# A change to a kernel

A Trainium2 kernel in raw Bass. Each change is traced through the code before it is run; then its result is given, and at the end why.

## The inputs

From the reference program:

~~~python
kernel_name = 'mk_gnn_resnorm_d2_gnn_r8_558a12'
~~~

The reference program's inputs, by name, type and shape:

~~~text
x: float32 [6250, 64]
src: int32 [200000]
dst: int32 [200000]
edge_type_50: int32 [200000]
L0_gnn_relation_emb: float32 [50, 64]
L0_gnn_fc_w: float32 [64, 128]
L0_gnn_fc_b: float32 [64]
L1_gnn_initial_weight: float32 [64, 64]
L1_gnn_w_ih: float32 [12288, 4096]
L1_gnn_w_hh: float32 [12288, 4096]
L1_gnn_b_ih: float32 [12288]
L1_gnn_b_hh: float32 [12288]
~~~

## The kernel

This version passes the check below. Parts that the changes do not touch are left out, as marked.

~~~python
from contextlib import ExitStack
import concourse.bass as bass
from concourse import mybir
ALU = mybir.AluOpType
ACT = mybir.ActivationFunctionType
AX = mybir.AxisListType.X
F32 = mybir.dt.float32
BF16 = mybir.dt.bfloat16
I32 = mybir.dt.int32
P = 128
NODES = 125
BIG = float(2.0 ** 100)
# ... lines 13 to 17 left out
KT = 4
GE = KT * P
def ds(start, n):
    return bass.ds(start, n)
def loop(eng, lo, hi, step=1):
    return eng.bass.Fori(lo, hi, step, engines=(eng.engine,), hint_back_edge=True)
def wait(eng, sem, value):
    if isinstance(value, int) and value <= 0:
        return
    eng.wait_ge(sem, value)
def wait_tick(eng, tick, sem, value):
    if isinstance(value, int) and value <= 0:
        return
    eng.wait_ge(sem, value)
    eng.sem_inc(tick, 1)
class Chain:
    def __init__(self, eng, sem, tick=None):
        self.eng, self.sem, self.tick, self.base, self.n = eng, sem, tick, 0, 0
    def __call__(self, ins):
        self.n += 1
        ins.then_inc(self.sem, 1)
        self.eng.wait_ge(self.sem, self.base + self.n)
    def mark(self, ins):
        self.n += 1
        ins.then_inc(self.sem, 1)
    def sync(self):
        self.eng.wait_ge(self.sem, self.base + self.n)
    def loop(self, hi, step, per, body):
        assert hi % step == 0
        before = self.base + self.n
        with loop(self.eng, 0, hi - step + 1, step) as i0:
            self.base, self.n = i0 * per + before, 0
            body(i0, step)
            self.eng.sem_inc(self.tick, 1)
            assert self.n == per * step, (self.n, per)
        self.base, self.n = before + hi * per, 0
# ... lines 54 to 65 stand in the diff
LAGS = (0, 1, 2, 3, 4, 5, 6, 7, 8)
LAG = LAGS[-1]
UNROLL = 8
LO_AHEAD = 4
def pipelined(eng, n, body, table=None, top=0, link=None, each=1):
    def steps(i0, count, flags):
        number = blocks_from(eng, table, i0, count, top, each) if table is not None else None
        for u in range(count):
            body(i0 + u, u, flags(u), (lambda field, u=u: number(u, field)))
    steps(0, UNROLL, lambda u: tuple(u >= lag for lag in LAGS))
    before = link.base + link.n if link else 0
    with loop(eng, UNROLL, n - UNROLL + 1, UNROLL) as i0:
        if link:
            link.base, link.n = (i0 - UNROLL) * PER_GROUP + before, 0
        steps(i0, UNROLL, lambda u: (True,) * len(LAGS))
        assert not link or link.n == PER_GROUP * UNROLL, link.n
    if link:
        link.base, link.n = (n - UNROLL) * PER_GROUP + before, 0
    steps(n, LAG, lambda u: tuple(u < lag for lag in LAGS))
PER_GROUP = 3
def gnn_kernel(nc, x, src, dst, typ, relT, fc_w, fc_b, w_ih, w_hh, h_col, h_mat, b_ih, b_hh, out):
    N, C = x.shape
    E = src.shape[0]
    R = relT.shape[1]
    NB = N // NODES
    assert NB * NODES == N and NODES <= P and NB % 10 == 0 and NB <= 62
    PS = 125
    ES = E // PS
    assert PS * ES == E
    SORT = 2048
    BODY = ES // 512 * 512
# ... lines 97 to 102 left out
    OCTS = -(-(ES + (RUN - 1) * NB) // RUN)
# ... lines 104 to 109 left out
    MIN_ROUNDS = -(-(-(-E // GE)) // UNROLL)
    NGD = -(-(-(-E // GE)) // 8) * 8
    GP = NGD // 4
    GLAST = E // GE
    TD = NGD * KT
    W = 128
# ... lines 116 to 137 left out
    GW, GW_B = 2, 3
    GN = NG // 4
# ... lines 140 to 142 left out
    TW = C + 1 + R
    MAX_NEAR = -(-NB // GW)
    NBW = MAX_NEAR * GW_B
# ... lines 146 to 155 left out
    with ExitStack() as ctx:
# ... lines 157 to 198 left out
        tick = sem("tick")
# ... lines 200 to 207 left out
        class Project:
            def __init__(self, ph, tag, src, rhs, k, cols, ready, turned=None, ps=None):
                self.src, self.rhs, self.k, self.cols, self.ready = src, rhs, k, cols, ready
                self.turned = turned or ph.enter_context(nc.sbuf_tensor(f"turned_{tag}", [P, 2, 4, P], F32))
                self.ps_e, self.ps_a = ps or (ph.enter_context(nc.psum_tensor(f"ps_{n}_{tag}", [P, 2, 4, P], F32)) for n in "ea")
                self.turned_rdy, self.copied, self.made, self.taken = (
                    ph.enter_context(nc.semaphore(f"{n}_{tag}")) for n in ("turned_rdy", "copied", "made", "taken"))
            def product(self, pe, i):
# ... lines 216 to 218 left out
                for b in range(lo, hi):
                    mm = pe.matmul(self.ps_a[:, i % 2, b - lo, 0:self.cols], lhsT=self.turned[0:self.k, i % 2, b - lo, :],
                                   rhs=self.rhs[0:self.k, 0:self.cols], start=True, stop=True)
                mm.then_inc(self.made, 1)
            def step(self, pe, i):
                if i < len(cuts4):
# ... lines 225 to 227 left out
                    for b in range(lo, hi):
                        mm = pe.transpose(self.ps_e[0:self.k, i % 2, b - lo, :], self.src[:, b, 0:self.k], ident_f[:])
                    mm.then_inc(self.turned_rdy, 1)
# ... lines 231 to 235 left out
            def scalar(self, act, take=None, then={}):
                for i, (lo, hi) in enumerate(cuts4):
# ... lines 238 to 241 left out
                    act.activation(self.turned[0:self.k, i % 2, 0:hi - lo, :], self.ps_e[0:self.k, i % 2, 0:hi - lo, :],
                                   ACT.Copy).then_inc(self.copied, 1)
# ... lines 244 to 247 left out
            def take(self, eng, take, i):
                lo, hi = cuts4[i]
                eng.wait_ge(self.made, i + 1)
                take(lo, hi, self.ps_a[:, i % 2, 0:hi - lo, 0:self.cols]).then_inc(self.taken, 1)
        class Tables:
            def __init__(self, ph, hop, rows_rdy, a_all=None, turned=None, ps=None):
# ... lines 254 to 256 left out
                self.tab_rdy, self.tab_st = (ph.enter_context(nc.semaphore(f"{n}_{hop}")) for n in ("tab_rdy", "tab_st"))
            def tensor(self, pe):
                self.project.tensor(pe)
            def scalar(self, act, then={}):
                self.project.scalar(act, lambda lo, hi, ps: act.activation(self.a_all[:, lo:hi, :], ps, ACT.Copy), then)
# ... lines 262 to 277 left out
        with ExitStack() as ph:
# ... lines 279 to 364 left out
            ps_t = ps1("ps_t", [P, 2, 512])
# ... lines 366 to 370 left out
            tables = Tables(ph, 0, rows_rdy, a_all, a_turned, (ps_t[:].rearrange("p i (b q) -> p i b q", b=4), ps_a))
# ... lines 372 to 377 left out
            dtick1 = tick
# ... lines 379 to 384 left out
            no_oct, field, picked_j = (arena[:, 2 * SORT + i * OCTS:2 * SORT + (i + 1) * OCTS] for i in range(3))
# ... lines 386 to 402 left out
            def _(sp):
# ... lines 404 to 438 left out
            def _(pool):
# ... lines 440 to 451 left out
                def scatter(j, words):
# ... lines 453 to 456 left out
                    pool.indirect_dma_start(
                        out=rec_all, out_offset=bass.IndirectOffsetOnAxis(ap=row_all[:, j:j + 1], axis=0),
                        in_=words, in_offset=None).then_inc(scattered[h], 16)
# ... lines 460 to 473 left out
            def _(act):
                act.wait_ge(idx_ld, 48)
                act.activation(idx_i[:, 1, :], idx_i[:, 1, :], ACT.Copy, bias=float(DST_LEAD)).then_inc(dst_up, 1)
# ... lines 477 to 481 left out
                def evacuate(r):
                    act.wait_ge(piece_used, (r + 1) * KC)
                    wait(act, gate_st[r % 2], r // 2 * 64)
                    for j in range(4):
                        act.activation(gate_row[32 * j:32 * j + 1, r % 2, :], ps_gate[32 * j:32 * j + 1, r % 2, :], ACT.Copy
# ... lines 487 to 506 left out
            def _(pe):
                def piece(n):
# ... lines 509 to 512 left out
                    for j in range(4):
                        mm = pe.matmul(ps_gate[32 * j:32 * j + 1, r % 2, :], lhsT=h_sb[:, pc:pc + 1],
                                       rhs=ring[:, n % RING, j, :], start=(pc == 0), stop=(pc == KC - 1),
                                       skip_group_check=True)
                    mm.then_inc(piece_used, 1)
                def count(i):
                    pe.wait_ge(hot_rdy, i + 1)
                    for j in range(BATCH):
                        mm = pe.matmul(ps_deg[:, 0:NB], lhsT=lo_hot[:, i % 2, j, :], rhs=hi_hot[:, i % 2, j, 0:NB],
                                       start=(i == 0 and j == 0), stop=(i == batches - 1 and j == BATCH - 1),
                                       skip_group_check=True)
                    mm.then_inc(hot_used, 1)
                pe.wait_ge(const_rdy, 1)
                pe.wait_ge(h_ld, 16)
                for n in range(PIECES):
# ... lines 528 to 538 left out
                    if n == TURN_AT:
                        for i in range(8):
# ... lines 541 to 543 left out
                            for k in range(KT):
                                mm = pe.transpose(ps_t[:, i % 2, k * GP:(k + 1) * GP],
                                                  (grp_f, grp_hi)[v][:, c, k * P:(k + 1) * P], ident_f[0:GP, 0:GP])
                            mm.then_inc(tp_rdy, 1)
                    if n == LIM_AT:
                        pe.wait_ge(tp_used, 8)
                        pe.wait_ge(lim_rdy, 1)
                        for c in range(4):
                            pe.transpose(ps_t[:, 0, c * GP:(c + 1) * GP], lowest[:, c:c + 1].broadcast_to([GP, P]),
                                         ident_f[0:GP, 0:GP])
                        pe.transpose(ps_t[:, 1, 0:GP], span[:].broadcast_to([GP, P]), ident_f[0:GP, 0:GP]
# ... lines 555 to 562 left out
            def _(dve):
# ... lines 564 to 575 left out
                dve.sem_inc(blk_rdy, 1)
# ... lines 577 to 601 left out
                dve.sem_inc(const_rdy, 1)
# ... lines 603 to 605 left out
                at = 0
                for n, w in ((OCTS, RUN), (NB, 4), (NB, 2), (NB, 1)):
                    link.mark(dve.tensor_scalar(spare_row[:, at:at + n], iota_f[:, 0:n], float(w), spare_at[:], ALU.mult, ALU.add))
                    link.sync()
                    link(dve.tensor_scalar(spare_at[:], spare_at[:], float(w * n), None, ALU.add))
                    at += n
# ... lines 612 to 631 left out
                dve.sem_inc(cnt_rdy, 1)
# ... lines 633 to 680 left out
                dve.sem_inc(run_rdy, 1)
                oct_words = sort_a[:, 0:RUN * OCTS].rearrange("p (j w) -> p j w", w=RUN)
                link(dve.tensor_scalar(field, oct_words[:, :, RUN - 1], 13, 2 ** 13 - 1, ALU.logical_shift_right, ALU.bitwise_and))
                link(dve.scalar_tensor_tensor(out=field, in0=field, scalar=-(2.0 ** 13 - 1), in1=field,
                                              op0=ALU.add, op1=ALU.mult))
                link(dve.tensor_scalar(no_oct, field, 0.0, None, ALU.is_equal))
                for c in range(len(CUTS) - 1):
# ... lines 688 to 701 left out
                    dve.sem_inc(row_rdy, 1)
                dve.wait_ge(grp_ld, 160)
                link(dve.tensor_copy(grp_f, grp_dst))
                dve.sem_inc(grp_rdy, 1)
                link(dve.tensor_copy(grp_hi, grp_src))
                dve.sem_inc(grp_rdy, 1)
                for i in range(8):
                    v, q = i // 4, i % 4
                    dve.wait_ge(tp_rdy, i + 1)
                    dve.tensor_copy((dst_t, src_cols)[v][:, q * GP:(q + 1) * GP, :],
                                    ps_t[:, i % 2, 0:KT * GP].rearrange("p (k g) -> p g k", k=KT)).then_inc(tp_used, 1)
# ... lines 713 to 722 left out
                dve.sem_inc(lim_rdy, 1)
# ... lines 724 to 740 left out
                link.mark(dve.tensor_copy(win_f[:], ps_t[:, 0, 0:NGD]))
                link.mark(dve.tensor_copy(window0[:], ps_t[:, 0, 0:NGD]))
                link(dve.tensor_reduce(sw_f[:], ps_t[:, 1, 0:GP], AX, ALU.max))
# ... lines 744 to 750 left out
                dve.sem_inc(rows_rdy, 2)
# ... lines 752 to 782 left out
                for at in (2.0, 4.0, 6.0):
                    link(dve.tensor_scalar(left_i[:], left_two, at, None, ALU.is_equal))
                    link(dve.copy_predicated(rest_one[:].bitcast(I32), left_i[:], rest[:, :, int(at)].bitcast(I32)))
# ... lines 786 to 788 left out
                dve.sem_inc(row_rdy, 1)
                def hots(i, s):
                    wait(dve, hot_used, i - 1)
                    t = i * BATCH
                    dve.tensor_tensor(lo_hot[:, s], iota_b[:, 0:P].unsqueeze(1).broadcast_to([P, BATCH, P]),
                                      lo_t[:, ds(t, BATCH)].unsqueeze(2).broadcast_to([P, BATCH, P]), ALU.is_equal)
                    dve.tensor_tensor(hi_hot[:, s], iota_b[:, 0:64].unsqueeze(1).broadcast_to([P, BATCH, 64]),
                                      hi_t[:, ds(t, BATCH)].unsqueeze(2).broadcast_to([P, BATCH, 64]), ALU.is_equal
# ... lines 797 to 803 left out
                link(dve.tensor_scalar(sw_f[:], end_group[:, NB - 1:NB], float(UNROLL - 1), None, ALU.add))
# ... lines 805 to 888 left out
        zero_t = sb("zero_t", [P, P], BF16)
# ... lines 890 to 898 left out
        with ExitStack() as ph:
# ... lines 900 to 922 left out
            NR = NEAR_COLS * P
# ... lines 924 to 927 left out
            at = T1 + 5 * NR
            near_rows = arena.bitcast(BF16)[0:GN, 2 * at:2 * at + 4 * GW * P].rearrange("p (c w e) -> p c w e", c=4, w=GW)
            at += 2 * GW * P
            assert at <= ARENA
# ... lines 932 to 936 left out
            ps_tile = ph.enter_context(nc.psum_tensor("ps_tile", [P, 2, 4 * P], F32))
            ps_first = ph.enter_context(nc.psum_tensor("ps_first", [P, 3, 512], F32))
            ps_block = ph.enter_context(nc.psum_tensor("ps_block", [P, 512], F32))
# ... lines 940 to 944 left out
            def _(sp):
# ... lines 946 to 955 left out
            def _(pool):
                pool.memset(tab[:, NB:NBW, :], 0.0).then_inc(const_rdy, 1)
                for c in range(NEAR_COLS):
                    pool.indirect_dma_start(
                        out=near_rec[:, c, :], out_offset=None, in_=rec_tile,
                        in_offset=bass.IndirectOffsetOnAxis(ap=tile_at[0:GN, CHUNKS + c:CHUNKS + c + 1], axis=0)).then_inc(near_ld, 16)
                for c in range(CHUNKS):
                    pool.indirect_dma_start(
                        out=by_tile[:, c, :], out_offset=None, in_=rec_tile,
                        in_offset=bass.IndirectOffsetOnAxis(ap=tile_at[:, c:c + 1], axis=0)).then_inc(rec_ld, 16)
# ... lines 966 to 969 left out
            def _(pe):
                for c in range(4):
                    mm = pe.transpose(ps_block[:, c * GN:(c + 1) * GN], block4[:, c:c + 1].broadcast_to([GN, P]),
                                      ident_f[0:GN, 0:GN])
                mm.then_inc(turned_rdy, 1)
                pe.wait_ge(rec_ld, CHUNKS * 16)
                for r in range(TURNS):
                    wait(pe, fields_rdy, r - 1)
                    for c in range(4 * r, min(4 * r + 4, CHUNKS)):
                        mm = pe.transpose(ps_tile[:, r % 2, c % 4 * P:(c % 4 + 1) * P], by_tile[:, c, :].bitcast(F32), ident_f[:])
                    mm.then_inc(turned_rdy, 1)
# ... lines 981 to 987 left out
            def _(dve):
# ... lines 989 to 1023 left out
                dve.sem_inc(to_turn, 1)
# ... lines 1025 to 1029 left out
                dve.sem_inc(to_store, 1)
# ... lines 1031 to 1040 left out
                link.mark(dve.memset(zero_t[:], 0.0))
# ... lines 1042 to 1085 left out
                dve.sem_inc(to_store, 1)
                def behind(table, lag, each):
                    return table[0:1, BLOCK_LEAD - lag:BLOCK_LEAD - lag + NG + 8].rearrange("p (j t) -> p j t", t=each)[:, :, 0]
                for words, each, fields in (
                        (pe_words, 1, (behind(group_first, 1, 1), behind(group_block, 2, 1), behind(first_b, 1, 1))),
                        (act_words, 4, tuple(behind(group_block, lag, 4) for lag in (8, 7, 6, 5)))):
                    n = (NG + 8) // each
                    for f in range(len(fields) - 1):
                        link(dve.scalar_tensor_tensor(out=(words if f + 2 == len(fields) else words_i)[:, 0:n],
# ... lines 1095 to 1108 left out
            def _(act):
# ... lines 1110 to 1139 left out
        for hop in range(2):
            with ExitStack() as ph:
                def sbh(name, shape, dt=F32):
                    return ph.enter_context(nc.sbuf_tensor(f"{name}_{hop}", shape, dt))
                def psh(name, shape, dt=F32):
                    return ph.enter_context(nc.psum_tensor(f"{name}_{hop}", shape, dt))
                def semh(name):
                    return ph.enter_context(nc.semaphore(f"{name}_{hop}"))
                if hop:
                    with ExitStack() as st:
# ... lines 1150 to 1154 left out
                        at = 0
                        listed = arena[:, at:at + LIST_COLS].rearrange("p (c e) -> p c e", c=LC)
                        at += LIST_COLS
                        blk_i, blk_f, blk_in, rel_t, dst_far, no_edge = (
                            (arena if j == 0 else arena.bitcast(F32))[:, at + j * LIST_COLS:at + (j + 1) * LIST_COLS]
                            .rearrange("p (c e) -> p c e", c=LC) for j in range(6))
                        assert at + 6 * LIST_COLS <= ARENA
# ... lines 1162 to 1169 left out
                        ps_rel = st.enter_context(nc.psum_tensor("ps_rel", [P, 2, 4, P], F32))
                        ps_reach = st.enter_context(nc.psum_tensor("ps_reach", [P, 512], F32))
                        with nc.Block() as block:
                            @block.gpsimd
                            def _(pool):
                                for c in range(LC):
                                    pool.indirect_dma_start(
                                        out=listed[:, c, :], out_offset=None, in_=rec_tile,
                                        in_offset=bass.IndirectOffsetOnAxis(ap=list_tile[:, c:c + 1], axis=0)).then_inc(list_ld, 16)
                            @block.tensor
                            def _(pe):
                                tables.tensor(pe)
                                pe.wait_ge(to_turn, 2)
                                for r in range(-(-LC // 4)):
                                    for c in range(r * 4, min(r * 4 + 4, LC)):
                                        mm = pe.transpose(ps_rel[:, r % 2, c % 4, :], rel_t[:, c, :], ident_f[:])
                                    mm.then_inc(turned_rdy, 1)
# ... lines 1187 to 1189 left out
                            def _(act):
# ... lines 1191 to 1193 left out
                            def _(dve):
                                link = Chain(dve, dvt)
                                for n, (lo, hi) in enumerate(halves):
                                    finish(dve, link, n + 1, lo, hi)
                                    dve.sem_inc(rows_rdy, 1)
# ... lines 1199 to 1207 left out
                                dve.sem_inc(to_store, 1)
# ... lines 1209 to 1223 left out
                                dve.sem_inc(to_store, 1)
# ... lines 1225 to 1232 left out
                                    link.mark(dve.tensor_copy(list_rel[:, r * 4:r * 4 + n, :], ps_rel[:, r % 2, 0:n, :]))
                                dve.wait_ge(turned_rdy, LIST_AT + -(-LC // 4) + 1)
                                link(dve.tensor_reduce(sweeps_f[:, 1:2], ps_reach[:, 0:P].rearrange("p (a n) -> p a n", a=1), AX, ALU.max))
                                link(dve.tensor_scalar(sweeps_f[:, 1:2], sweeps_f[:, 1:2], 0.0, None, ALU.max))
                                link(dve.tensor_scalar(sweeps_i[:], sweeps_f[:, 1:2], 2.0 ** 14 / WIN, 64.0, ALU.mult, ALU.add))
                                link(dve.tensor_scalar(sweeps_i[:], sweeps_i[:], 14, None, ALU.logical_shift_right))
                                link(dve.tensor_copy(sweeps_f[:, 1:2], sweeps_i[:]))
                                link(dve.tensor_scalar(sweeps_f[:, 1:2], sweeps_f[:, 1:2], 1.0, None, ALU.add))
                                link(dve.tensor_tensor(n_sweeps[:], sweeps_f[:, 0:1], sweeps_f[:, 1:2], ALU.max))
                            @block.sync
                            def _(sp):
                                sp.wait_ge(to_store, 3)
                                sp.dma_start(list_lo_d.rearrange("(c p) e -> p c e", p=P), lo_b[:]).then_inc(list_st, 16)
                                sp.wait_ge(to_store, 4)
                                for j, v in enumerate((list_blk, first_i)):
                                    sp.dma_start(list_tab_d[j].rearrange("(c p) -> p c", p=P), v[:], allow_slow_non_contiguous=True
                                                 ).then_inc(list_st, 16)
                                tables.sync(sp)
                                sp.wait_ge(list_st, 96)
                stage_idx = sbh("stage_idx", [P, 2, 16], I32)
                rows = sbh("rows", [P, 8, KT, W])
                heads = arena.bitcast(BF16)[:, 0:8 * sum(HEAD)].rearrange("p (b e) -> p b e", b=8)
                lo_wide, code_wide = heads[:, :, 0:HEAD[0]], heads[:, :, HEAD[0]:]
                hot_t = sbh("hot_t", [P, 2, KT, 2, P], BF16)
                hot_near = sbh("hot_near", [P, 2, GW + GW_B, P])
                lower = sbh("lower", [P, 4, GE], BF16)
                x_sum = sbh("x_sum", [P, KT, R])
                s_raw = sbh("s_raw", [P, 2, KT])
                score = sbh("score", [P, 2, KT])
                masked, prob_t, prob = (sbh(n, [P, 2, GE]) for n in ("masked", "prob_t", "prob"))
                m_old = sbh("m_old", [P, 4])
# ... lines 1264 to 1274 stand in the diff
                     "prob_rdy", "summed", "added", "near_rdy", "gathered", "kept", "dvh"))
                lo_in = [semh(f"lo_in{i}") for i in range(2)]
                assert MAX_NEAR < 64
                dtick = tick
                landed = [semh(f"landed{i}") for i in range(8)]
                staged = [semh(f"staged{h}") for h in range(2)]
                def live(eng):
                    return eng.value_load(n_extra[0:1, 0:1], min_val=0, max_val=NG // UNROLL - MIN_ROUNDS) + MIN_ROUNDS
                def sweeps_of(eng):
                    return eng.value_load(n_near[0:1, 0:1], min_val=1, max_val=MAX_NEAR)
                def rows_in(g, u):
                    return (g - u) * 16 + (u - u % 2) * 16 + 32
                with nc.Block() as block:
                    @block.sync
                    def _(sp):
                        def half(it, h):
                            for g in range(4):
                                wait_tick(sp, tick, landed[h * 4 + g], it * ((KT - NEAR) * 16))
                            sp.dma_start(stage_idx[:, h, :], dst_e[:, ds((it * 8 + h * 4) * KT, 16)]).then_inc(staged[h], 16)
                        def head_rows(g, u):
                            wait_tick(sp, tick, lo_in[u % 2], rows_in(g, u) - 32)
                            wait_tick(sp, tick, lower_rdy, g - 7)
                            wait_tick(sp, tick, hot_t_rdy, g - 7)
                            n = (GW + GW_B) * P
                            sp.dma_start(lo_wide[:, u % 8], lo_d[ds(g, 1), :].broadcast_to([P, HEAD[0]])).then_inc(lo_in[u % 2], 16)
                            sp.dma_start(code_wide[:, u % 8, 0:n], code_d[ds(g, 1), 0:n].broadcast_to([P, n])
                                         ).then_inc(lo_in[u % 2], 16)
                        def round_of(it, last=False):
                            for u in range(8):
                                if not last or u + LO_AHEAD < 8:
                                    head_rows(it * 8 + u + LO_AHEAD, u + LO_AHEAD)
# ... lines 1306 to 1310 left out
                        for g in range(LO_AHEAD):
                            head_rows(g, g)
                        round_of(0)
                        with loop(sp, 1, rounds - 1) as it:
                            round_of(it)
                        round_of(rounds - 1, last=True)
                    @block.gpsimd
                    def _(pool):
                        def half(it, h):
                            g0 = it * 8 + h * 4
                            wait_tick(pool, tick, summed, g0 - 7)
                            wait_tick(pool, tick, staged[h], it * 16 + 16)
                            for g in range(4):
                                if g:
                                    wait_tick(pool, tick, summed, g0 + g - 7)
                                for k in range(NEAR, KT):
                                    if k == NEAR:
                                        wait_tick(pool, tick, p_turned, g0 + g - 6)
                                    else:
                                        wait_tick(pool, tick, x_rdy, g0 + g - 1)
                                    j = g * KT + k
                                    pool.indirect_dma_start(
                                        out=rows[:, h * 4 + g, k, :], out_offset=None, in_=tab_d[hop],
                                        in_offset=bass.IndirectOffsetOnAxis(ap=stage_idx[:, h, j:j + 1], axis=0)
                                    ).then_inc(landed[h * 4 + g], 16)
                        pool_n = live(pool)
                        for h in range(2):
                            half(0, h)
                        with loop(pool, 1, pool_n) as it:
                            for h in range(2):
                                half(it, h)
# ... lines 1342 to 1352 stand in the diff
                                pe.wait_ge(near_rdy, sweeps * g + (w + 1))
                                for k, at0, width, at in parts:
                                    at = pe.snap(pe.bass.s_assert_within(
# ... lines 1356 to 1362 stand in the diff
                        def spread(g, p):
                            wait(pe, score_rdy, g + 1)
                            wait(pe, masked_rdy, g - 1)
                            for k in range(KT):
                                mm = pe.transpose(ps_s[:, p, k * P:(k + 1) * P],
                                                  score[:, p, k:k + 1].broadcast_to([P, P]), ident_f[:])
                            mm.then_inc(s_spread, 1)
                        def turn_prob(g, p):
                            wait(pe, exp_rdy, g + 1)
                            wait(pe, prob_rdy, g)
                            for k in range(KT):
                                mm = pe.transpose(ps_p[:, k * P:(k + 1) * P], prob_t[:, p, k * P:(k + 1) * P],
                                                  ident_f[:])
# ... lines 1376 to 1382 stand in the diff
                                for j in range(3):
                                    mm = pe.matmul(ps_x[:, p, k * R:(k + 1) * R], lhsT=hot_t[:, p, k, 0, :],
                                              rhs=a_split[:, ds(bb, 1), j, :].rearrange("p a r -> p (a r)"),
                                              start=False, stop=(j == 2))
                            mm.then_inc(x_rdy, 1)
                        def sums(g, p, u):
                            wait(pe, landed[u], (g - u) * ((KT - NEAR) * 2) + (KT - NEAR) * 16)
                            wait(pe, prob_rdy, g + 1)
                            wait(pe, added, g - 1)
                            for k in range(KT):
                                mm = pe.matmul(ps_g[:, p, 0:C + 1], lhsT=prob[:, p, k * P:(k + 1) * P],
                                               rhs=rows[:, u, k, 0:C + 1], start=(k == 0), stop=(k == KT - 1))
                            mm.then_inc(summed, 1)
# ... lines 1396 to 1401 stand in the diff
                                sums(i - 7, (u - 7) % 2, (u - 7) % 8)
                            if stages[6]:
                                turn_prob(i - 6, u % 2)
                            if stages[1]:
                                gather(i - 1, (u - 1) % 8, (u - 1) % 2, number(0), number(2))
                        pe.sem_inc(gathered, 2)
                        pipelined(pe, live(pe) * UNROLL, body, pe_words, NB - 1)
                    @block.scalar
                    def _(act):
                        def body(i, u, stages, number):
                            z = stages[1]
                            if stages[6]:
                                g, q = i - 6, u % 2
                                wait(act, p_turned, g + 1)
                                wait(act, summed, g - 1)
                                act.activation(prob[:, q, :], ps_p[:], ACT.Copy).then_inc(prob_rdy, 1)
                            if stages[5]:
                                g, q = i - 5, (u - 5) % 2
                                wait(act, masked_rdy, g + 1)
                                wait(act, p_turned, g - 1)
                                act.activation(prob_t[:, q, :], masked[:, q, :], ACT.Exp, bias=m_new[:, q:q + 1], scale=-1.0)
                                wait(act, added, g - 3)
                                act.activation(alpha[:, (u - 5) % 4:(u - 5) % 4 + 1], m_old[:, (u - 5) % 4:(u - 5) % 4 + 1], ACT.Exp,
                                               bias=m_new[:, q:q + 1], scale=-1.0).then_inc(exp_rdy, 1)
                            if stages[8]:
                                wait(act, added, i - 7)
                                wait(act, kept, i - 1)
                                stored = act.activation(acc[:, ds(number(0), 1), :].rearrange("p a c -> p (a c)"),
                                                        block_sum[:, u % 2, :], ACT.Copy)
                                if not z:
                                    stored.then_inc(kept, 1)
                            if z:
# ... lines 1434 to 1440 stand in the diff
                                act.activation(lower[:, (u - 1) % 4, :].rearrange("p (k e) -> p k e", k=KT),
                                               lo_wide[:, (u - 1) % 8].rearrange("p (k s e) -> p k s e", k=KT, s=2)[:, :, 0, :],
                                               ACT.Abs, bias=far_bias[:], scale=BIG).then_inc(lower_rdy, 1)
                        act_sweeps = sweeps_of(act)
                        pipelined(act, live(act) * UNROLL, body, act_words, NB - 1, each=4)
                    @block.vector
                    def _(dve):
                        link = Chain(dve, dvh)
                        sweeps = sweeps_of(dve)
                        past = dve.snap(((sweeps + 62) >> 6) + 1)
                        link.mark(dve.memset(m_new[:], -NO_SCORE))
                        link.mark(dve.memset(block_sum[:], 0.0))
                        link.sync()
                        dve.sem_inc(dtick, 1)
                        def body(i, u, stages, _):
                            steady = all(stages)
                            if stages[3]:
                                g, q, v = i - 3, (u - 3) % 2, (u - 3) % 8
                                if not steady:
                                    wait(dve, kept, g + 1)
                                wait(dve, landed[v], (g - v) * ((KT - NEAR) * 2) + (KT - NEAR) * 16)
                                wait(dve, x_rdy, g + 1)
                                link.mark(dve.tensor_tensor(x_sum[:], ps_x[:, q, 0:KT * R].rearrange("p (k r) -> p k r", k=KT),
                                                            rows[:, v, :, SC:SC + R], ALU.add))
                                sum_at = link.base + link.n
                            if stages[5]:
                                g, p, r = i - 5, (u - 5) % 2, (u - 5) % 4
                                if not steady:
                                    wait(dve, exp_rdy, g - 1)
                                    wait(dve, lower_rdy, g + 1)
                                    link.sync()
                                wait(dve, s_spread, g + 1)
                                dve.sem_inc(dtick, 1)
                                dve.tensor_tensor_reduce(masked[:, p, :], lower[:, (u - 5) % 4, :],
                                                         ps_s[:, p, :], 1.0, m_old[:, r:r + 1],
                                                         ALU.add, ALU.min, m_new[:, p:p + 1]).then_inc(masked_rdy, 1)
                            if stages[3]:
                                dve.wait_ge(link.sem, sum_at)
                                dve.sem_inc(dtick, 1)
                                link.mark(dve.tensor_reduce(s_raw[:, q, :], x_sum[:], AX, ALU.min))
                            if stages[4]:
# ... lines 1482 to 1484 left out
                                wait(dve, masked_rdy, g)
                                link.mark(dve.tensor_tensor(m_old[:, r:r + 1], m_new[:, 1 - p:2 - p], m_cap[:, ds(g, 1)], ALU.max))
                            if stages[1]:
# ... lines 1488 to 1493 left out
                            if stages[3]:
# ... lines 1495 to 1498 left out
                                dve.scalar_tensor_tensor(out=score[:, q, :], in0=s_raw[:, q, :], scalar=0.2,
                                                         in1=s_raw[:, q, :], op0=ALU.mult, op1=ALU.min
                                                         ).then_inc(score_rdy, 1)
                            if stages[0]:
                                wait(dve, lo_in[u % 2], rows_in(i, u))
                                dve.sem_inc(dtick, 1)
                                with dve.bass.Fori(0, sweeps, 1, engines=(dve.engine,)) as t:
                                    dve.wait_ge(gathered, sweeps * i + (t + past))
                                    n = GW + GW_B
                                    dve.tensor_scalar(hot_near[:, u % 2, 0:n].rearrange("p b e -> p (b e)"), code_wide[:, u % 8, 0:n * P],
                                                      node_code[:, ds(t, 1)], None, ALU.is_equal).then_inc(near_rdy, 1)
                            if stages[7]:
# ... lines 1511 to 1513 left out
                                wait(dve, kept, i - 1)
                                dve.sem_inc(dtick, 1)
                                dve.scalar_tensor_tensor(out=block_sum[:, q, :], in0=block_sum[:, 1 - q, :],
                                                         scalar=alpha[:, (u - 7) % 4:(u - 7) % 4 + 1],
                                                         in1=ps_g[:, q, 0:C + 1], op0=ALU.mult, op1=ALU.add
                                                         ).then_inc(added, 1)
                        n = live(dve) * UNROLL
                        pipelined(dve, n, body, link=link)
                        dve.wait_ge(added, n)
                        dve.sem_inc(dtick, 1)
        with ExitStack() as ph:
# ... lines 1525 to 1539 left out
            rows = tab[:, NB:NBW].rearrange("p b w -> p (b w)").bitcast(BF16)[:, 0:4 * KT * 3 * C].rearrange("p (g k j c) -> p g k j c", g=4, k=KT, j=3)
# ... lines 1541 to 1570 left out
            with ExitStack() as st:
                x_rdy, parts_rdy, y_st, dvy = map(seml, ("x_rdy", "parts_rdy", "y_st", "dvy"))
                times_w = Project(st, "y", x0, weight, C, C, x_rdy)
                with nc.Block() as block:
                    @block.vector
                    def _(dve):
# ... lines 1577 to 1590 left out
                        for n, (lo, hi) in enumerate(halves):
# ... lines 1592 to 1595 left out
                            dve.sem_inc(x_rdy, 1)
# ... lines 1597 to 1611 left out
                    def _(act):
# ... lines 1613 to 1617 left out
                    def _(pe):
                        times_w.tensor(pe)
                    @block.sync
                    def _(sp):
# ... lines 1622 to 1632 left out
            (near_rdy, summed, tick, dvl, fin_rdy, out_st, hot_rdy, gathered, got_rdy, win_rdy, spread_out,
# ... lines 1634 to 1644 left out
            with nc.Block() as block:
                @block.sync
                def _(sp):
                    sweeps = sp.value_load(n_sweeps[0:1, 0:1], min_val=1, max_val=NB // 2 + 1)
                    def list_rows(w, it, m):
                        n = w * LG + it * LG_IT + m
                        wait_tick(sp, tick, hot_rdy, n + 1)
                        sp.dma_start(list_lo[:, m % 3, :], list_lo_d.rearrange("(g k) e -> g (k e)", k=KT)[ds(it * LG_IT + m, 1), :]
                                     .broadcast_to([P, GE])).then_inc(lo_in[m % 3], 16)
                    with loop(sp, 0, sweeps) as w:
                        with loop(sp, 0, ITS) as it:
                            for h in range(2):
                                wait_tick(sp, tick, summed, w * NP + it * 8 + (h * 4 - 4 + AHEAD))
                                sp.dma_start(stage_idx[:, h, :], src_cols[:, ds(it * 8 + (JG + h * 4), 4), :]
# ... lines 1659 to 1667 left out
                def _(pool):
                    sweeps = pool.value_load(n_sweeps[0:1, 0:1], min_val=1, max_val=NB // 2 + 1)
                    with loop(pool, 0, sweeps) as w:
                        with loop(pool, 0, ITS) as it:
                            for h in range(2):
                                f0 = w * NP + it * 8 + h * 4
                                wait_tick(pool, tick, summed, f0 - 3 + AHEAD)
                                wait_tick(pool, tick, staged[h], (w * ITS + it) * 16 + 16)
                                for g in range(4):
                                    if g:
                                        wait_tick(pool, tick, summed, f0 + g - 3 + AHEAD)
                                    for k in range(KT):
                                        j = g * KT + k
                                        if k:
                                            wait_tick(pool, tick, spread_out, w * LT + it * LT_IT
                                                      + (SPREAD_LEAD + -(-((h * 4 + g - 4) * KT + k) * LT_IT // (8 * KT))))
                                        pool.indirect_dma_start(
                                            out=rows[:, g, k].rearrange("p j c -> p (j c)"), out_offset=None, in_=y_d,
                                            in_offset=bass.IndirectOffsetOnAxis(ap=stage_idx[:, h, j:j + 1], axis=0)
                                        ).then_inc(landed[h * 4 + g], 16)
                @block.tensor
                def _(pe):
                    pe.sem_inc(summed, AHEAD)
                    pe.sem_inc(gathered, 6)
                    pe.sem_inc(spread_out, SPREAD_LEAD)
                    sweeps = pe.value_load(n_sweeps[0:1, 0:1], min_val=1, max_val=NB // 2 + 1)
                    for b in range(7):
                        pe.matmul(ps_all[:, b * 512:(b + 1) * 512], lhsT=zero_b[:, 0:P], rhs=zero_b, start=True, stop=True,
                                  skip_group_check=True)
                    def load(table, start, n, top):
                        _, v = pe.bass.values_load_multi_w_load_instructions(
                            table[0:1, ds(start, n)], engines=(pe.engine,), min_val=0, max_val=top,
                            skip_runtime_bounds_check_because="the table is held below the number of blocks")
                        return v
                    def gather(w, it, i, blocks):
# ... lines 1703 to 1706 left out
                        for j in range(2):
                            k = (2 * i + j) % KT
                            mm = pe.matmul(ps_got[:, j * 3 * C:(j + 1) * 3 * C],
                                           lhsT=from_node[:, i // 2 % 3, k * P:(k + 1) * P],
                                           rhs=y_parts[:, ds(blocks[k], 1)].rearrange("p b j c -> p (b j c)"),
                                           start=True, stop=True, skip_group_check=True)
                        mm.then_inc(gathered, 1)
                    def spread(w, it, i, slots):
                        f = w * (LT // 2) + it * (LT_IT // 2) + i
                        pe.wait_ge(got_rdy, f + 2)
                        for j in (2 * i, 2 * i + 1):
                            pe.wait_ge(win_rdy, w * LT + it * LT_IT + (j + 1))
                            for k in range(WIN):
                                for s in range(3):
                                    mm = pe.matmul(ps_total[:, ds(slots[j % KT] + k, 1), :].rearrange("p a c -> p (a c)"),
                                                   lhsT=to_node[:, j % 4, k * P:(k + 1) * P], rhs=got[:, j % 4, s, :],
                                                   start=False, stop=(s == 2), skip_group_check=True)
                            mm.then_inc(spread_out, 1)
                    def pool_group(w, it, q, slot):
# ... lines 1726 to 1728 left out
                        for j in range(2):
                            for k in range(KT):
                                for s in range(3):
                                    mm = pe.matmul(ps_total[:, ds(slot + j, 1), :].rearrange("p a c -> p (a c)"),
                                                   lhsT=near[:, u % 2, k, j * P:(j + 1) * P], rhs=rows[:, u, k, s, :],
                                                   start=False, stop=(s == 2), skip_group_check=True)
                        mm.then_inc(summed, 1)
                    with loop(pe, 0, sweeps) as w:
                        wait_tick(pe, tick, tab_new, w + 1)
# ... lines 1738 to 1753 left out
                def _(dve):
                    link = Chain(dve, dvl)
                    dve.sem_inc(hot_rdy, 3)
                    dve.sem_inc(tab_new, 1)
                    sweeps = dve.value_load(n_sweeps[0:1, 0:1], min_val=1, max_val=NB // 2 + 1)
# ... lines 1759 to 1764 left out
                    def to_nodes(w, it, j):
                        dve.wait_ge(spread_out, w * LT + it * LT_IT + (j + 1 + SPREAD_LEAD - TO_PLACES))
                        dve.tensor_scalar(to_node[:, j % 4, :], wins_list[:],
                                          list_rel.rearrange("p c t -> p (c t)")[:, ds(it * LT_IT + j, 1)], None, ALU.is_equal
                                          ).then_inc(win_rdy, 1)
                    def windows(w, it, q):
                        dve.wait_ge(summed, w * NP + it * 8 + (q - 1 + AHEAD))
                        for k in range(KT):
                            ins = dve.tensor_scalar(near[:, q % 2, k, :], wins[:].rearrange("p j n -> p (j n)"),
                                                    rel_dst[:, ds(it * 8 + (JG + q), 1), k], None, ALU.is_equal)
                        ins.then_inc(near_rdy, 1)
                    with loop(dve, 0, sweeps) as w:
# ... lines 1777 to 1799 left out
                        dve.sem_inc(tab_new, 1)
                        dve.sem_inc(tick, 1)
                    link.base, link.n = sweeps * 9, 0
                    link(dve.tensor_tensor(y[:, 0:WIN - 1], y[:, 0:WIN - 1], ps_total[:, NB:SLOTS, :], ALU.add))
                    for n, (lo, hi) in enumerate(halves):
# ... lines 1805 to 1812 left out
                        dve.sem_inc(fin_rdy, 1)
                @block.scalar
                def _(act):
                    act.sem_inc(got_rdy, 1)
                    sweeps = act.value_load(n_sweeps[0:1, 0:1], min_val=1, max_val=NB // 2 + 1)
                    with loop(act, 0, sweeps) as w:
                        with loop(act, 0, ITS) as it:
                            for i in range(LT_IT // 2):
# ... lines 1821 to 1823 left out
                                act.activation(got[:, 2 * (i % 2):2 * (i % 2) + 2].rearrange("p b j c -> p (b j c)"), ps_got,
                                               ACT.Copy).then_inc(got_rdy, 1)
# ... lines 1826 to 1850 left out
~~~

## The check

Each version is built for the chip and then run in the instruction-level simulator with its race detector on. The run must end, and the outputs must be finite and agree with the reference within bounds. A version can fail by a data race, a semaphore race, a deadlock, NaN or inf, wrong values, a read of memory that it has not written, or a refusal by the build. The simulator fills memory that was never written with NaN and refuses most reads of bytes that still belong to an earlier tile. The race detector takes semaphore waits and drains, with what follows from them, as order. Queue order serves between TensorE's matmuls and transposes, except in the row-tile case below; on another engine it does not order a compute instruction's write after an earlier compute instruction's read, whatever the distance. It also counts as data races, when nothing orders them, two engines on one PSUM bank and 32-partition quadrant, reads included; two matmuls from different row tiles of one tiling mode into one bank and quadrant; and two Pool instructions in which different Q7 cores both read or both write the same 16 partitions, the cores being counted from each operand's start partition. A wait on an engine's compute instruction covers its earlier compute instructions. Most reads of SBUF or PSUM bytes last written under another tensor's name are refused, padding included.

## Change 1, to the kernel above

~~~diff
--- before.py
+++ after.py
@@ -54,12 +54,14 @@
 def blocks_from(eng, table, i0, n, top, each):
     words = -(-n // each)
     at = i0 if each == 1 else i0 // each if isinstance(i0, int) else i0 >> (each // 2)
-    _, v = eng.bass.values_load_multi_w_load_instructions(
-        table[0:1, ds(at, words)], engines=(eng.engine,), min_val=0, max_val=2 ** 30 - 1,
-        skip_runtime_bounds_check_because="a word holds at most five numbers of six bits")
+    loaded = []
     def number(u, field):
+        if not loaded:
+            loaded.append(eng.bass.values_load_multi_w_load_instructions(
+                table[0:1, ds(at, words)], engines=(eng.engine,), min_val=0, max_val=2 ** 30 - 1,
+                skip_runtime_bounds_check_because="a word holds at most five numbers of six bits")[1])
         return eng.snap(eng.bass.s_assert_within(
-            (v[u // each] >> (u % each * (24 // each) + field * 6)) & 63, 0, top,
+            (loaded[0][u // each] >> (u % each * (24 // each) + field * 6)) & 63, 0, top,
             skip_runtime_bounds_check_because="the table is held below the number of blocks"))
     return number
 BLOCK_LEAD = 8
@@ -1264,11 +1266,11 @@
                 m_new = sbh("m_new", [P, 2])
                 alpha = sbh("alpha", [P, 4])
                 block_sum = sbh("block_sum", [P, 2, C + 1])
-                ps_t = psh("ps_t", [P, 512])
+                ps_t = psh("ps_t", [P, 2, 512])
                 ps_x = psh("ps_x", [P, 2, 512])
                 ps_s = psh("ps_s", [P, 2, GE])
                 ps_p = psh("ps_p", [P, GE])
-                ps_g = psh("ps_g", [P, 2, 512])
+                ps_g = psh("ps_g", [P, 2, 256])
                 (hot_t_rdy, lower_rdy, x_rdy, score_rdy, s_spread, masked_rdy, exp_rdy, p_turned,
                  prob_rdy, summed, added, near_rdy, gathered, kept, dvh) = map(semh, (
                      "hot_t_rdy", "lower_rdy", "x_rdy", "score_rdy", "s_spread", "masked_rdy", "exp_rdy", "p_turned",
@@ -1342,11 +1344,12 @@
                     @block.tensor
                     def _(pe):
                         sweeps = sweeps_of(pe)
+                        def clear(g, p):
+                            wait(pe, kept, g - 1)
+                            pe.sem_inc(tick, 1)
+                            pe.matmul(ps_t[:, p, 0:1], lhsT=zero_t[:], rhs=zero_t[:, 0:1], start=True, stop=True,
+                                      skip_group_check=True)
                         def gather(g, u, p, first, first_late):
-                            wait(pe, kept, g)
-                            pe.sem_inc(tick, 1)
-                            pe.matmul(ps_t[:, 0:1], lhsT=zero_t[:], rhs=zero_t[:, 0:1], start=True, stop=True,
-                                      skip_group_check=True)
                             with pe.bass.Fori(0, sweeps, 1, engines=(pe.engine,)) as w:
                                 parts = [(0, 0, GW, first + w * GW)]
                                 parts.append((1, GW, GW_B, first_late + w * GW_B))
@@ -1356,7 +1359,7 @@
                                         at, 0, NBW - width, skip_runtime_bounds_check_because=
                                         "the first block is held so low that the last sweep ends in the table"))
                                     for b in range(width):
-                                        mm = pe.matmul(ps_t[:, k * TW:(k + 1) * TW], lhsT=hot_near[:, p, at0 + b, :],
+                                        mm = pe.matmul(ps_t[:, p, k * TW:(k + 1) * TW], lhsT=hot_near[:, p, at0 + b, :],
                                                        rhs=tab[:, ds(at + b, 1), 0:TW].rearrange("p a c -> p (a c)"),
                                                        start=False, stop=(b == width - 1), skip_group_check=True)
                                 mm.then_inc(gathered, 1)
@@ -1376,7 +1379,10 @@
                             mm.then_inc(p_turned, 1)
                         def scores(g, p, u, bb):
                             wait(pe, hot_t_rdy, g + 1)
-                            wait(pe, score_rdy, g - 1)
+                            if isinstance(g, int) and g < UNROLL:
+                                wait(pe, score_rdy, g - 1)
+                            else:
+                                wait(pe, masked_rdy, g - 3)
                             for k in range(KT):
                                 pe.matmul(ps_x[:, p, k * R:(k + 1) * R], lhsT=hot_t[:, p, k, 1, :], rhs=far_type[:],
                                           start=True, stop=False)
@@ -1396,6 +1402,8 @@
                         def body(i, u, stages, number):
                             if stages[2]:
                                 scores(i - 2, u % 2, (u - 2) % 8, number(1))
+                            if stages[1]:
+                                clear(i - 1, (u - 1) % 2)
                             if stages[4]:
                                 spread(i - 4, u % 2)
                             if stages[7]:
@@ -1434,7 +1442,7 @@
                                 g, v = i - 1, (u - 1) % 8
                                 act.wait_ge(gathered, act_sweeps * g + (act_sweeps + 2))
                                 n = NEAR
-                                act.activation(rows[:, v, 0:n, 0:TW], ps_t[:, 0:n * TW].rearrange("p (k w) -> p k w", k=n), ACT.Copy
+                                act.activation(rows[:, v, 0:n, 0:TW], ps_t[:, (u - 1) % 2, 0:n * TW].rearrange("p (k w) -> p k w", k=n), ACT.Copy
                                                ).then_inc(kept, 1)
                                 wait(act, lo_in[(u - 1) % 2], rows_in(i - 1, u - 1))
                                 wait(act, masked_rdy, i - 4)
~~~

### Trace

**Step 1. The hunks, in order.**
- `blocks_from`: the table load moves into the first call of `number`. It touches engine registers and `pe_words`/`act_words`.
- PSUM tensors: `ps_t` grows from [P, 512] to [P, 2, 512] F32. `ps_g` shrinks from [P, 2, 512] to [P, 2, 256].
- TensorE `clear(g, p)`: the zeroing matmul leaves `gather`. Its wait goes from `kept >= g` to `kept >= g - 1`, and it targets `ps_t[:, p]`.
- `gather` matmuls target `ps_t[:, p, ...]`.
- `scores`: past the prologue, `score_rdy >= g - 1` becomes `masked_rdy >= g - 3`.
- TensorE `body`: `clear(i - 1, (u - 1) % 2)` comes between `scores` and `spread`.
- ScalarE copy to `rows` reads `ps_t[:, (u - 1) % 2, ...]`.

**Step 2. PSUM space.** A bank is 2 KiB per partition. The old sum was 1 + 2 + 2 + 1 + 2 = 8 banks. The new one is `ps_t` 4096 B, `ps_x` 4096 B, `ps_s` 2·512·4 = 4096 B, `ps_p` 2048 B and `ps_g` 2·256·4 = 2048 B. That is 16384 B, again 8 banks. Both halves of `ps_g` are now in one bank, where each used to own one.

**Step 3. Lazy load.** Does any use precede the load? `number` appends the registers before it indexes `loaded[0]`. Each `steps` call makes a new list, so the loop trip has its own load inside the loop. In TensorE's prologue the first use is `number(1)` or `number(0)`, at the top of a body. `number(0)` for `gather` is evaluated before the inner `Fori`. ScalarE's prologue never has `stages[8]`, so it loads nothing there and needs nothing.

**Step 4. `ps_t` reuse.** `clear(g)` waits for `kept >= g - 1`, so ScalarE has copied groups 0 to g-2. Group g-2 was the last user of parity p. For g = 2 that is `kept >= 1`, group 0 copied. The copy of group g-1 may still run, but on the other bank. ScalarE's wait `act_sweeps * g + (act_sweeps + 2)`, less the initial 2, means every sweep of group g is complete.

**Step 5. Accumulation in `ps_t`.** `clear` has `start=True`, which clears the bits of its 2 KiB bank and writes 0 in column 0 over all partitions. The `scores`, `spread`, `sums` and `turn_prob` matmuls that now come between it and `gather` use other banks. The first part then adds to 0 in column 0 and overwrites elsewhere, and later sweeps add. `zero_t` is written by `dve.memset(zero_t[:], 0.0)` in the earlier phase. The values hold.

**Step 6. `scores` reuse of `ps_x`.** Group g overwrites the bank of group g-2. `masked_rdy >= g - 3` means the masked reduce of group g-4 is done, which VectorE issues in its iteration g+1. In that iteration `stages[3]` comes first, with the `x_sum` read of `ps_x` for group g-2. A wait on an engine's compute instruction covers its earlier compute instructions. At g = 6, the first loop trip, the wait is `masked_rdy >= 3`: group 2, VectorE iteration 7, after `x_sum` of group 4. No cycle follows, since masked(g-4) needs `spread(g-4)` from TensorE iteration g, and `scores(g)` is in iteration g+2.

**Step 7. `rows` reuse.** With `gather` able to run further ahead, can ScalarE's copy for g = i-1 hit a read of group g-8? In the same iteration `stages[6]` waits for `summed >= i - 7`, so group i-8 = g-7 is summed. The slot is free of TensorE reads. VectorE's old read is covered through `masked_rdy`, waited on in earlier trips.

**Step 8. `ps_g`: bits.** `sums(g, p)` begins with `start=(k == 0)`, which clears the bits of both halves. Each group is one unbroken run of KT matmuls, and the other half's group is already closed. The data in the other half stays, so values do not break here.

**Step 9. `ps_g`: who reads while TensorE writes?** `sums` has `wait(pe, added, g - 1)`, so VectorE has finished only groups 0 to g-2. VectorE's last step reads `in1=ps_g[:, q, 0:C + 1]` for group g-1 and increments `added` to g. Does another wait order that read before `sums(g)`?

Take g = 9, in TensorE iteration 16. The read of group 8 is in VectorE iteration 15, at `stages[7]`, the last block of the body. Waits before `sums(9)`:
- `scores(14)`: `hot_t_rdy >= 15`, the one-hot of group 14, apparently the left-out `stages[1]` block; and `masked_rdy >= 11`, group 10, the `stages[5]` block of iteration 15. Both blocks precede `stages[7]`.
- `clear(15)`: `kept >= 14`, the ScalarE copy of group 13, which depends on gathers and on `masked_rdy >= 10`.
- `spread(13)`: `score_rdy >= 14`, group 12, VectorE iteration 15, the later `stages[3]` block, again before `stages[7]`. `masked_rdy >= 12` is group 11, which VectorE makes in iteration 16.

**Step 10. Correction to that last item.** `spread(g')` waits for `masked_rdy >= g' - 1`. With g' = 13 this is 12, so groups 0 to 11 are masked. Group 11 has i - 5 = 11, hence VectorE iteration 16. That masked reduce is queued after the `stages[7]` instruction of iteration 15. By the rule that a wait covers an engine's earlier instructions, it covers the read of group 8. **Step 11. The index again.** In iteration i = 16, `spread(i - 4, ...)` is `spread(12)`, not `spread(13)`. So its waits are `score_rdy >= 13` (group 12, VectorE iteration 15) and `masked_rdy >= 11` (group 10, VectorE iteration 15). Both lie before `stages[7]` of iteration 15, and step 10's cover falls away.

**Step 12. Remaining waits of `sums(9)`.** `prob_rdy >= 10` is ScalarE's probability copy of group 9 in its iteration 15. It needs `p_turned >= 10` and `summed >= 8`; ScalarE's strongest earlier wait on `added`, in `stages[8]` of iteration 14, is `added >= 7`. `landed` comes from gathers gated by `summed`, `p_turned` and `x_rdy` of earlier groups. The preceding `gather(14)` needs `near_rdy` from VectorE iteration 14. None covers `added >= 9`.

With one sweep the opposite order is absent too: the read of group 8 must follow `sums(8)`, and its printed `kept >= 14` rests on group 13's gather in TensorE iteration 14. Lines 1511 to 1513 are left out, but likely hold no wait for `sums(9)`. Thus TensorE may write half 1 while VectorE reads half 0 of one bank, over all four quadrants. The Trainium skill's PSUM page says such a pair collides even at disjoint columns. The same gap already exists at `sums(1)`, with `added >= 0` against VectorE's read of group 0.

**Step 13. Weighing.** The `ps_t` split, the lazy load and the `masked_rdy` wait hold. The packed `ps_g` keeps a wait fit for two banks, with both halves now in one. The forecast is a data race, a PSUM bank conflict between `sums(g)` and VectorE's read of group g-1; no wrong value or hang is expected before it.

Verdict before the run: it fails with a data race (chance of passing: 5 in 100).

### Result

The version failed with a data race.

~~~text
PsumBankConflict: PSUM bank conflict (core 0): PE WRITE(ps_g_0) and the earlier DVE READ(ps_g_0) both use PSUM bank 7, partitions 0-31, and nothing orders them: the earlier instruction is DVE instruction #1459 and engine PE is only synchronized with DVE instructions through #1457.
Prior Instruction I-12763 : DVE TensorScalarPtr out=[dt.float32@block_sum_0_set:[[130, 128], [1, 65]]] in=[dt.float32@block_sum_0_set+65:[[130, 128], [1, 65]], dt.float32@alpha_0_set:[[4, 128], [1, 1]], dt.float32@ps_g_0_set:[[512, 128], [1, 65]]] op0=AluOpType.mult reverse0=False op1=AluOpType.add reverse1=False apply_transpose=False is_tensor_scalar_addr=False is_scalar_tensor_tensor=True is_tensor_tensor_scan=False negate_second_output=False  update:S[added_0]++1
Current Instruction I-10519 :  PE Matmult wait:S[added_0]>=R[PE_tmp_10508] out=[dt.float32@ps_g_0_set+256:[[512, 128], [1, 65]]] in=[dt.float32@rows_0_set+512:[[4096, 128], [1, 65]], dt.float32@prob_0_set+512:[[1024, 128], [1, 128]]] start_tensor_calc=True stop_tensor_calc=False tile_size=(128, 128) tile_position=(0, 0) 
~~~

## Trying a fix

Steps 9 and 12 found it: bank 7 is the packed `ps_g_0`; DVE #1459 reads it, PE knows only #1457. `sums` needs `added >= g`, but after `gather`: with several sweeps, VectorE's `gathered` waits stand before that read and need this iteration's `gather`.

~~~diff
--- before.py
+++ after.py
@@ -1395,5 +1395,5 @@
                             wait(pe, landed[u], (g - u) * ((KT - NEAR) * 2) + (KT - NEAR) * 16)
                             wait(pe, prob_rdy, g + 1)
-                            wait(pe, added, g - 1)
+                            wait(pe, added, g)
                             for k in range(KT):
                                 mm = pe.matmul(ps_g[:, p, 0:C + 1], lhsT=prob[:, p, k * P:(k + 1) * P],
@@ -1407,10 +1407,10 @@
                             if stages[4]:
                                 spread(i - 4, u % 2)
-                            if stages[7]:
-                                sums(i - 7, (u - 7) % 2, (u - 7) % 8)
                             if stages[6]:
                                 turn_prob(i - 6, u % 2)
                             if stages[1]:
                                 gather(i - 1, (u - 1) % 8, (u - 1) % 2, number(0), number(2))
+                            if stages[7]:
+                                sums(i - 7, (u - 7) % 2, (u - 7) % 8)
                         pe.sem_inc(gathered, 2)
                         pipelined(pe, live(pe) * UNROLL, body, pe_words, NB - 1)
~~~

`added >= g` puts VectorE's read of group g-1 before `sums(g)` touches the shared bank. That read is in VectorE iteration g+6; every `near_rdy` of that iteration can now be answered by `gather` in TensorE iteration g+7, so no cycle appears. PSUM stays at eight banks. The printed readers of `prob` and `rows` wait on `summed` itself. The remaining risk is a left-out line that relied on the old order of `sums`, which seems unlikely. Chance of passing: 86 in 100.

The patched version passed the check.

The run confirms that `added >= g` ends the conflict and that moving `sums` builds and completes on the check's inputs; no chip run was made. It does not prove the move necessary, as the wait alone was not run. The patch cures the fault, and the shared bank requires the added order. It gives up `sums(g)` overlapping VectorE's read of group g-1. The printed code shows no other packed pair. The try's sentence on "readers of `prob` and `rows`" is false as written: the printed waits on `summed` belong to the writers, ScalarE's copies into `prob` and `rows` and the Pool queue's gathers into `rows`, while VectorE reads `rows` with no wait on `summed`. The writers' waits are what keep the later `sums` safe.

## Why change 1 failed

The rule comes from the check: two engines on one PSUM bank and 32-partition quadrant must be ordered, whatever columns they touch. With `[P, 2, 512]` the two parities owned separate banks, so `wait(pe, added, g - 1)`, which covers the previous user of the same half, was enough.

A chip could meet the fault: the Trainium skill's PSUM page reports `PSUM_COLLISION` and wrong reads when such accesses overlap, disjoint columns included.

The trace in hindsight. The forecast was right. Steps 9, 11 and 12 decided it; step 12 also named `sums(1)` against group 0.

Step 9 is false in "`spread(13)`: `score_rdy >= 14`, group 12": TensorE iteration 16 runs `spread(12)`, with `score_rdy >= 13`, group 12. Step 10 is false in taking g' = 13 for a wait ahead of `sums(9)`. Step 11 corrects both.

Two smaller slips do not affect the verdict. Step 3 is false in "at the top of a body": in TensorE's prologue the first use is `number(0)`, evaluated for `gather` at the end of the body for u = 1. Step 5 is false in placing `scores` between `clear` and `gather`: in `body`, `scores` precedes `clear`, and only `spread`, `sums` and `turn_prob` come between. In the patched version `sums` follows `gather`, so it no longer does.

Step 12's remark on lines 1511 to 1513 rests on left-out code.

The patched version keeps the `ps_t` split, the moved `clear`, the lazy load and the wait `masked_rdy >= g - 3` of step 6. Its pass supports them together; none was run alone.

To carry over. When two halves of a double-buffered PSUM tensor are packed into one bank, recount the waits: wherever the halves share a 32-partition quadrant, one engine's access to either half must be ordered with the other engine's access to either half. Here that means the read of the immediately preceding group, not just the previous user of the same half.
